# A change to a kernel

A Trainium2 kernel in raw Bass. Each change is traced through the code before it is run; then its result is given, and at the end why.

## The inputs

From the reference program:

~~~python
kernel_name = 'mk_conv_attn_hybrid_d4_conv_nhwc768_r4_7e69f8'
~~~

The reference program's inputs, by name, type and shape:

~~~text
x: float32 [8, 16, 16, 192]
L0_conv_qkv_w: float32 [192, 576]
L0_conv_qkv_b: float32 [576]
L0_conv_proj_w: float32 [192, 192]
L0_conv_proj_b: float32 [192]
L0_conv_rel_pos_h: float32 [27, 16]
L0_conv_rel_pos_w: float32 [27, 16]
L0_conv_norm1_w: float32 [192]
L0_conv_norm1_b: float32 [192]
L0_conv_norm2_w: float32 [192]
L0_conv_norm2_b: float32 [192]
L0_conv_fc1_w: float32 [192, 768]
L0_conv_fc1_b: float32 [768]
L0_conv_fc2_w: float32 [768, 192]
L0_conv_fc2_b: float32 [192]
L1_conv_w_qkv: float32 [192, 576]
L1_conv_b_qkv: float32 [576]
L1_conv_w_proj: float32 [192, 192]
L1_conv_b_proj: float32 [192]
L1_conv_rel_pos_h: float32 [63, 16]
L1_conv_rel_pos_w: float32 [63, 16]
L2_attn_W_kqv: float32 [192, 576]
L2_attn_b_kqv: float32 [576]
L2_attn_W_proj: float32 [192, 192]
L2_attn_b_proj: float32 [192]
L2_ffn_router_w: float32 [8, 192]
L2_ffn_w1: float32 [8, 512, 192]
L2_ffn_w2: float32 [8, 192, 512]
L3_attn_w_qkv: float32 [192, 576]
L3_attn_w_out: float32 [192, 192]
L3_attn_b_out: float32 [192]
L3_ffn_w_router: float32 [4, 192]
L3_ffn_gamma1: float32 [192]
L3_ffn_beta1: float32 [192]
L3_ffn_w1: float32 [1344, 192]
L3_ffn_b1: float32 [1344]
L3_ffn_w2: float32 [384, 960]
L3_ffn_b2: float32 [384]
~~~

## The kernel

This version passes the check below. Parts that the changes do not touch are left out, as marked.

~~~python
from contextlib import ExitStack
import numpy as np
import concourse.bass as bass
from concourse import mybir
F32 = mybir.dt.float32
BF16 = mybir.dt.bfloat16
ALU = mybir.AluOpType
ACT = mybir.ActivationFunctionType
AX = mybir.AxisListType
B, HH, WW, D = 8, 16, 16, 192
NTOK = HH * WW
HEADS, HD = 12, 16
QUADS, QH = 3, 4
IMGS = 2
TURNS = B // IMGS
T = IMGS * NTOK
TT = T // 128
# ... lines 18 to 20 left out
RR = 16
INNER = WS * WS
EDGE = NTOK - INNER
BLOCK = NPAD // 2
EB = 2 * WS
MLP = 4 * D
NM = MLP // 128
E2, I2 = 8, 512
EARLY = 5
E3 = 4
CAP = NTOK // 2
SEGS = [(0, 24), (24, 48), (48, 96), (96, 192)]
MASKED = -1e30
VW = 2 * HD
WL = 2 * QUADS * 128 + D
class Attn:
    def __init__(self, name, scale, rel=0, pad=False, causal=False):
        self.name, self.scale, self.rel, self.pad, self.causal = name, scale, rel, pad, causal
        kinds = ("pads", "full") if pad else ("full",)
        self.units = [(kind, 2 * s + k) for s in range(QUADS) for kind in kinds for k in range(2)]
        self.per = 2 * len(kinds)
        self.lag = 5 if pad else 3
L0 = Attn("l0", HD ** -0.5, rel=WS, pad=True)
L1 = Attn("l1", HD ** -0.5, rel=HH)
L2 = Attn("l2", HD ** -0.5, causal=True)
L3 = Attn("l3", D ** -0.5)
L4 = Attn("l4", HD ** -0.5)
# ... lines 48 to 58 stand in the diff
WITH_B2_HIDDEN = "SchShTShcWhScTScSVTScSVScV"
WITH_B2_NEXT = "ScnSnTSncWnScTScSVTScSVScV"
class Signals:
    def __init__(self, nc, ctx, loop, names, per):
        self.sem = {n: ctx.enter_context(nc.semaphore(f"{loop}_{n}")) for n in names}
        self.per = {n: per.get(n, 1) for n in names}
        self.made = dict.fromkeys(names, 0)
class Port:
    def __init__(self, signals):
        self.s = signals
        self.seen = dict.fromkeys(signals.sem, 0)
        self.base = dict(self.seen)
        self.stage(0, 0)
        self.starting = True
    def stage(self, turn, coming=None, rounds=0, looping=False):
        self.turn, self.coming, self.rounds, self.looping = turn, coming, rounds, looping
        self.starting = False
        self.seen["dve_step"] = 0
    def next(self, name, n=1):
        self.seen[name] += n
        return self.s.sem[name], self.rounds * self.s.per[name] + self.seen[name]
    def passed(self, name, n):
        self.seen[name] += n
    def mark(self):
        self.base = dict(self.seen)
    def behind(self, name, n):
        return self.base[name] + n > self.seen[name]
# ... lines 86 to 96 left out
NAMES = ["dve_step", "var_ready", "rstd_ready", "gvar_ready", "grstd_ready", "rows_ready", "turned", "xt_ready",
         "xt0_ready", "xt1_ready", "q01_mm", "q2k0_mm", "k12_mm", "v_mm", "q01_ready", "q2k0_ready", "k12_ready",
         "v_ready", "rel_mm", "rel_ready", "strips_ready", "packed", "n_var", "n_rstd", "n_rows", "n_turned", "n_xt0",
         "n_xt1", "sc_mm", "max_done", "neg_mm", "shift_done", "st_mm", "exp_done", "pv_mm", "at_ready", "back_mm",
         "div_done", "proj_mm", "fc1_mm", "h_ready", "fc2_mm", "stat_ready", "stat_mm", "gate_mm", "gate_in",
         "gate_exp", "turn_end", "waited"]
NAMES_B = ["dve_step", "pool_step", "var_ready", "rstd_ready", "rows_ready", "y_normed", "y_ready", "xg_ready", "turned", "xt_ready",
           "q01_mm", "q2k0_mm", "k12_mm", "v_mm", "q01_ready", "q2k0_ready", "k12_ready", "v_ready",
           "n_var", "n_rstd", "n_rows", "n_turned", "n_xt", "n_q01_mm", "n_q2k0_mm", "n_k12_mm", "n_v_mm", "n_q01_ready",
           "n_q2k0_ready", "n_k12_ready", "n_v_ready", "sc_mm", "max_done", "neg_mm", "shift_done", "st_mm", "exp_done",
           "pv_mm", "at_ready", "back_mm", "div_done", "proj_mm", "ffn2_mm", "fc1_mm", "h_ready", "gate_mm", "gate_in",
           "gate_exp", "choice_in", "choice_mm", "side_free", "turn_end", "waited"]
def play(plan, attend, **sides):
    at = dict.fromkeys("STVW", 0)
    for piece in plan:
# ... lines 112 to 114 left out
        elif sides[piece] is not None:
# ... lines 116 to 121 left out
def round_a(q, run, jobs, more):
    first, a1, a2, a3 = jobs
    run(q, L0, 1, WITH_A1_L0, c=a1(q, 0))
    run(q, L1, 0, WITH_A1_L1, c=a1(q, 1))
    run(q, L1, 1, WITH_A2, c=a2(q, 0))
    run(q, L2, 0, WITH_A2, c=a2(q, 1))
    run(q, L2, 1, WITH_A3_L2, c=a3(q, 0), n=first(q, 0) if more else None)
    if more:
        run(q, L0, 0, WITH_A3_L0, c=a3(q, 1), n=first(q, 1))
# ... lines 131 to 135 left out
    for im in range(IMGS):
# ... lines 137 to 152 left out
def by_window(z, packed):
# ... lines 154 to 156 left out
    for hs, ws, at in parts:
        n = (hs.stop - hs.start) * (ws.stop - ws.start)
        if len(z.shape) == 2:
            out.append((z.rearrange("p (h w) -> p h w", h=HH)[:, hs, ws],
                        packed[:, at:at + n].rearrange("p (h w) -> p h w", h=hs.stop - hs.start)))
        else:
            out.append((z.rearrange("p s (h w) -> p s h w", h=HH)[:, :, hs, ws],
                        packed[:, :, at:at + n].rearrange("p s (h w) -> p s h w", h=hs.stop - hs.start)))
    return out
def program(nc, a, out, per):
    with ExitStack() as ctx:
# ... lines 168 to 176 left out
        xt = sb("xt", CH + 1, 2, T)
# ... lines 178 to 210 left out
        ties = sb("ties", 128, 2, NTOK)
# ... lines 212 to 223 left out
        hid2 = zone[:, 0:8 * T].rearrange("p (m t) -> p m t", m=8)
# ... lines 225 to 256 left out
        ident = sb("ident", 128, 128)
# ... lines 258 to 263 left out
        ps = ctx.enter_context(nc.psum_tensor("ps", [128, 8, 512], F32))
# ... lines 265 to 271 left out
        sm = Signals(nc, ctx, "m", ["dve_step", "var_ready", "rstd_ready", "rows_ready", "turned", "xt0_ready",
# ... lines 273 to 275 left out
        loads_qkv = [(ident[:, :], a["ident"]), (cols[:, :, :], a["cols"]), (one16[:, :], a["one16"]), (wts["l0"], a["lw0"])]
# ... lines 277 to 282 left out
        loads_b = [(lw2[:, :, :, :], a["lwb"]), (gb3[:, :, :], a["gb3"]), (ties[:, :, :], a["ties"])]
# ... lines 284 to 289 left out
        @block.sync
        def _(sp):
            tokens = a["x"].rearrange("(t p) d -> p t d", p=128)
            sp.dma_start(xall[:, 0:TT, :], tokens[:, 0:TT, :]).then_inc(ld_x, 16)
            for dst, src in loads_qkv:
                sp.dma_start(dst, src).then_inc(ld_qkv, 16)
            for dst, src in loads_rel:
                sp.dma_start(dst, src).then_inc(ld_rel, 16)
            for dst, src in loads_rest:
                sp.dma_start(dst, src).then_inc(ld_rest, 16)
            sp.dma_start(xall[:, TT:, :], tokens[:, TT:, :]).then_inc(ld_x_rest, 16)
            for dst, src in loads_b:
                sp.dma_start(dst, src).then_inc(ld_b, 16)
            sp.wait_ge(sa.sem["proj_mm"], (TURNS - 1) * 3 * IMGS + 2 * IMGS)
            sp.dma_start(moe1, a["moe1"]).then_inc(ld_moe, 16)
            sp.dma_start(moe2[:, 0:EARLY], a["moe2"][:, 0:EARLY]).then_inc(ld_moe, 16)
            sp.wait_ge(sa.sem["proj_mm"], TURNS * 3 * IMGS)
            sp.dma_start(moe2[:, EARLY:], a["moe2"][:, EARLY:]).then_inc(ld_late, 16)
            sp.wait_ge(sm.sem["turn_end"], TURNS)
            for dst, src in loads_ffn:
                sp.dma_start(dst, src).then_inc(ld_ffn, 16)
            with sp.Fori(0, TURNS) as t:
                sp.wait_ge(sbb.sem["turn_end"], (t + 1) * IMGS)
                sp.dma_start(out.rearrange("(t p) d -> p t d", p=128)[:, bass.ds(t * TT, TT), :],
                             turn_x(t)).then_inc(stored, 16)
            sp.wait_ge(stored, 16 * TURNS)
        @block.tensor
# ... lines 317 to 325 stand in the diff
                    for j in range(2):
                        r0 = 32 * (2 * (i % 2) + j)
                        r, rr = slice(r0, r0 + 32), slice(r0, r0 + 32)
                        if kind == "pads":
                            o = ps[:, j, 0:NPAD]
                            if at == 0:
                                last = mm(o, qb[r, im, s, 128:NTOK], kpad[r, s, :], True, False)
                            else:
                                last = mm(o, relt[rr, im, s, 128:NTOK], epad[rr, :], False, True)
                            continue
                        half = at // 2 if l.rel else at
                        hs = slice(half * 128, half * 128 + 128)
                        o = ps[:, j, half * NTOK:(half + 1) * NTOK]
                        if l.causal:
                            last = pe.matmul(ps[:, j, half * 128:half * 256 + 128], qb[r, im, s, hs],
                                             kb[r, im, s, 0:128 + 128 * half], start=False, stop=True,
                                             skip_group_check=True)
                        elif l.rel and at % 2:
                            last = mm(o, relt[rr, im, s, hs], es[l.name][rr, :], False, True)
                        else:
                            last = mm(o, qb[r, im, s, hs], kb[r, im, s, :], True, not l.rel)
                    return last
                def second_scores(unit, at):
                    kind, i = unit
                    s = i // 2
                    for j in range(2):
                        r0 = 32 * (2 * (i % 2) + j)
                        r, rr = slice(r0, r0 + 32), slice(r0, r0 + 32)
                        half = at // 2 if l.rel else at
                        if kind == "pads":
                            ks = slice(half * BLOCK, (half + 1) * BLOCK)
                            o = ps[0:BLOCK, 2 + j, half * EDGE:(half + 1) * EDGE]
                            if at % 2 == 0:
                                last = mm(o, kpad[r, s, ks], qm[r, s, INNER:], True, False)
                            else:
                                last = mm(o, epad[rr, ks], relt[rr, im, s, INNER:], False, True)
# ... lines 362 to 367 left out
                        elif l.rel and at % 2:
                            last = mm(o, es[l.name][rr, hs], relt[rr, im, s, :], False, True)
                        else:
                            last = mm(o, kb[r, im, s, hs], qm[r, s, :], True, not l.rel)
                    return last
                def masks(front, back):
                    wide = [128, 2, 128]
                    for j in range(2):
                        if front is not None:
                            pe.matmul(ps[:, j, :].rearrange("p (f k) -> p f k", f=2)[:, :, 0:128], ident16[:, :],
                                      tri16[:, :].unsqueeze(1).to_broadcast(wide), start=True, stop=False,
                                      skip_group_check=True)
                        if back is not None:
                            pe.matmul(ps[:, 2 + j, :].rearrange("p (f k) -> p f k", f=2)[:, :, 0:128], tri16[:, :],
                                      ident16[:, :].unsqueeze(1).to_broadcast(wide), start=True, stop=False,
                                      skip_group_check=True)
                def scores(k):
# ... lines 385 to 387 left out
                    if front and k and q.behind("max_done", k):
                        pe.wait_ge(*q.to("max_done", k))
                    if back:
                        if q.behind("shift_done", b // l.per + 1):
                            pe.wait_ge(*q.to("shift_done", b // l.per + 1))
                        if b and q.behind("exp_done", b):
                            pe.wait_ge(*q.to("exp_done", b))
# ... lines 395 to 400 left out
                            last = first_scores(front, at)
                            if at == parts1 - 1:
                                last.then_inc(*q.adds("sc_mm"))
                        if at < parts2:
                            last = second_scores(back, at)
                            if at == parts2 - 1:
                                last.then_inc(*q.adds("st_mm"))
                def shift(s):
                    if q.behind("max_done", l.per * (s + 1)):
                        pe.wait_ge(*q.to("max_done", l.per * (s + 1)))
                    for half in range(2):
                        last = pe.transpose(ps[:, 5, half * 128:half * 128 + 128], neg[:, s % 2, half, :], ident[:, :])
                    last.then_inc(*q.adds("neg_mm"))
                def values(s):
                    if q.behind("exp_done", l.per * (s + 1)):
                        pe.wait_ge(*q.to("exp_done", l.per * (s + 1)))
                    bank, t0 = (4, s * NTOK) if s < 2 else (5, NTOK)
                    for k in range(2):
                        c0 = 128 * k if l.causal else 0
                        for j in range(QH):
                            last = mm(ps[32 * j:32 * j + 32, bank, t0 + c0:t0 + NTOK], vb[:, im, k, s * QH + j, :],
                                      pk[:, (2 * s + j // 2) % 4, j % 2, k, 0:NTOK - c0], k == 0, k == 1)
                        if l.pad and k == 0:
                            for block in range(2):
                                for j in range(QH):
                                    mm(ps[32 * j:32 * j + 32, bank, t0 + INNER:t0 + NTOK], vpad[:, s * QH + j, :],
# ... lines 427 to 437 stand in the diff
                            if l.rel:
                                pe.wait_ge(*q.next("strips_ready"))
                            if l.pad:
                                pe.wait_ge(*q.next("packed"))
                                pe.wait_ge(const_ready, 1)
                            q.mark()
                        scores(k)
                    elif kind == "T":
                        shift(k)
                    elif kind == "W":
# ... lines 448 to 453 stand in the diff
                return piece
            def run(q, l, im, plan, **sides):
                play(plan, paired(q, l, im), **sides)
            def flip(q, z, im):
                for c in range(2):
                    for i in range(2):
                        last = pe.transpose(ps[0:CH + 1, 6 + c, i * 128:(i + 1) * 128],
                                            z[:, 2 * im + i, c * CH:c * CH + CH + 1], ident[:, :])
                last.then_inc(*q.adds("turned"))
            def quad_b(l, xi, s, bank, at):
                for c in range(2):
                    last = mm(ps[:, bank, at:at + NTOK], wts[l.name][:, c, s * 128:(s + 1) * 128], xi[:, c, :],
                              c == 0, c == 1)
                return last
            def value_rows(l, xi, bank):
                for i in range(2):
                    for c in range(2):
                        last = mm(ps[:, bank, i * D:(i + 1) * D], xi[:, c, i * 128:(i + 1) * 128],
                                  wts[l.name][:, c, 768:768 + D], c == 0, c == 1)
                return last
            def qkv_a(q, l, im):
                xi = xt[:, :, im * NTOK:(im + 1) * NTOK]
                xk = xp if l.pad else xi
                quad_b(l, xi, 0, 6, 0)
                quad_b(l, xi, 1, 6, NTOK).then_inc(*q.adds("q01_mm"))
                yield
                quad_b(l, xi, 2, 7, 0)
                quad_b(l, xk, 3, 7, NTOK).then_inc(*q.adds("q2k0_mm"))
                yield
                pe.wait_ge(*q.next("q01_ready"))
                quad_b(l, xk, 4, 6, 0)
                quad_b(l, xk, 5, 6, NTOK).then_inc(*q.adds("k12_mm"))
                yield
                pe.wait_ge(*q.next("q2k0_ready"))
                value_rows(l, xk, 7).then_inc(*q.adds("v_mm"))
                yield
                if l.rel:
                    rwt = relw[l.name]
                    if l.pad:
                        pe.wait_ge(ld_rel, 16 * len(loads_rel))
# ... lines 494 to 499 stand in the diff
                            last = pe.matmul(o[:, :, k, :], rwt[:, 0, at % l.rel, :], qi[:, :, at, :],
                                             start=k == 0, stop=True, skip_group_check=True)
                        last.then_inc(*q.adds("rel_mm"))
# ... lines 503 to 508 stand in the diff
                            last = pe.matmul(o[:, :, :, k], rwt[:, 1, at % l.rel, :], qi[:, :, :, at],
                                             start=k == 0, stop=True, skip_group_check=True)
                        last.then_inc(*q.adds("rel_mm"))
                        yield
            def first_a(q, im):
                yield
                yield
                pe.wait_ge(*q.next("n_rows"))
                rows_in = 2 * (1 - im)
                for c in range(2):
                    for i in range(2):
                        last = pe.transpose(ps[0:CH + 1, 6 + c, i * 128:(i + 1) * 128],
                                            xn[:, rows_in + i, c * CH:c * CH + CH + 1], ident[:, :])
                last.then_inc(*q.adds("n_turned"))
                yield
                pe.wait_ge(*q.next("n_xt0"))
                pe.wait_ge(*q.next("n_xt1"))
                yield from qkv_a(q, L0, im)
            def project(q, l, im):
                for i in range(2):
                    t0 = im * NTOK + i * 128
                    for c in range(2):
                        last = mm(ps[:, 6, i * D:(i + 1) * D], xt[:, c, t0:t0 + 128], wp[:, LAYERS.index(l), c, :],
# ... lines 532 to 537 stand in the diff
                for i in range(2):
                    t0 = im * NTOK + i * 128
                    for c in range(2):
                        last = mm(ps[:, 6, i * n:(i + 1) * n], xt[0:CH, c, t0:t0 + 128], w[:, c, :], c == 0, c == 1)
                last.then_inc(*q.adds("gate_mm"))
                yield
# ... lines 544 to 550 stand in the diff
                pe.wait_ge(*q.next("xt0_ready"))
                pe.wait_ge(*q.next("xt1_ready"))
                for k, bank in enumerate((6, 7, 6)):
                    if k == 2:
                        pe.wait_ge(*q.next("h_ready"))
                    for m in (2 * k, 2 * k + 1):
                        for c in range(2):
                            last = mm(ps[:, bank, m % 2 * NTOK:(m % 2 + 1) * NTOK], fc1[:, c, m * 128:(m + 1) * 128],
                                      xi[:, c, :], c == 0, c == 1)
                    last.then_inc(*q.adds("fc1_mm"))
                    yield
                pe.wait_ge(*q.next("h_ready"))
                for i in range(2):
                    o = ps[:, 7, i * D:(i + 1) * D]
                    mm(o, ones[0:1, :], fc2b[:, :], True, False)
                    for m in range(NM):
                        if i == 0 and m == 4:
                            pe.wait_ge(*q.next("h_ready"))
                        last = mm(o, hid[:, m, i * 128:(i + 1) * 128], fc2[:, m, :], False, m == NM - 1)
                    if i:
                        last.then_inc(*q.adds("fc2_mm"))
                    yield
                pe.wait_ge(*q.next("rows_ready"))
                flip(q, x, im)
                yield
                pe.wait_ge(*q.next("stat_ready"))
                mm(ps[0:CH, 6, NTOK:NTOK + 2], ggrp[:, :], gst[:, 0, :]).then_inc(*q.adds("stat_mm"))
                yield
                pe.wait_ge(*q.next("stat_ready"))
# ... lines 580 to 592 stand in the diff
                yield from qkv_a(q, L2, im)
# ... lines 594 to 600 stand in the diff
                pe.wait_ge(*q.next("gate_in"))
                yield
            def first_b(q, im):
                t_bank, q01_bank, q2k0_bank, k12_bank, v_bank = (0, 1, 2, 3, 2) if im else (2, 3, 2, 0, 1)
                yield
                yield
                pe.wait_ge(*q.next("n_rows"))
                for c in range(2):
                    for i in range(2):
                        at = c * NTOK + i * 128
                        last = pe.transpose(ps[0:CH + 1, t_bank, at:at + 128], xn[:, 2 * im + i, c * CH:c * CH + CH + 1],
                                            ident[:, :])
                last.then_inc(*q.adds("n_turned"))
                yield
                pe.wait_ge(*q.next("n_xt"))
                quad_b(L3, xp, 0, q01_bank, 0)
                quad_b(L3, xp, 1, q01_bank, NTOK).then_inc(*q.adds("n_q01_mm"))
                yield
                if im:
                    pe.wait_ge(*q.next("n_q01_ready"))
                    yield
                quad_b(L3, xp, 2, q2k0_bank, 0)
                quad_b(L3, xp, 3, q2k0_bank, NTOK).then_inc(*q.adds("n_q2k0_mm"))
                yield
                if not im:
                    pe.wait_ge(*q.next("n_q01_ready"))
                    pe.wait_ge(*q.next("n_q2k0_ready"))
# ... lines 628 to 638 left out
            def hidden_b(q, im):
                xi = xt[:, :, im * NTOK:(im + 1) * NTOK]
                for k, bank in enumerate((2, 3, 2)):
                    if k == 2:
                        pe.wait_ge(*q.next("h_ready"))
                    for m in (2 * k, 2 * k + 1):
                        for c in range(2):
                            last = mm(ps[:, bank, m % 2 * NTOK:(m % 2 + 1) * NTOK], ffn1[:, c, m * 128:(m + 1) * 128],
# ... lines 647 to 651 left out
            def back(q, im, free):
# ... lines 653 to 655 left out
                elif free:
                    pe.wait_ge(*q.next(free))
                pe.wait_ge(*q.next("at_ready"))
                for i in range(2):
                    for s in range(QUADS):
                        last = pe.transpose(ps[:, 6 + i, s * 128:(s + 1) * 128], ou[:, s, i * 128:(i + 1) * 128],
                                            ident[:, :])
# ... lines 663 to 668 left out
            def chain_b1(q, im):
                yield from back(q, im, "after qkv" if im else "side_free")
                yield from project(q, L3, im)
                pe.wait_ge(*q.next("rows_ready"))
                flip(q, lx, im)
                yield
                yield from gate_logits(q, rout[:, :, E2:E2 + E3], im)
                pe.wait_ge(*q.next("choice_in"))
                pe.sem_inc(*q.adds("waited"))
                for e in range(E3):
                    for half in range(2):
                        at = (e % 2) * NTOK + half * 128
                        last = pe.transpose(ps[:, 6 + e // 2, at:at + 128],
                                            p4[:, half, e:e + 1].to_broadcast([128, 128]), ident[:, :])
# ... lines 683 to 687 left out
                for half in range(2):
                    for e in range(E3):
                        for k in range(3):
                            last = mm(ps[:, 6, half * E3 + e:half * E3 + e + 1], ahead[:, e, 2 * k + half, :],
# ... lines 692 to 710 left out
            def chain_b2(q, im):
                yield from back(q, im, "side_free" if im else "after qkv")
                h = hids[im]
                for i in range(2):
                    o = ps[:, 6, i * D:(i + 1) * D]
                    rows_i = slice(i * 128, (i + 1) * 128)
                    for m in range(4):
                        mm(o, h[:, m, rows_i], ffn2[:, m, 0, :], m == 0, False)
                    yield
                    for m in range(4, NM):
                        mm(o, h[:, m, rows_i], ffn2[:, m, 0, :], False, False)
                    for c in range(2):
                        t0 = im * NTOK + i * 128
                        last = mm(o, xt[:, c, t0:t0 + 128], ffn2a[:, c, 0, :], False, c == 1)
# ... lines 725 to 739 left out
            mm(ps[:, 0, 0:E2], ones[:, :], imp[:, :]).then_inc(imp_mm, 1)
            def over(q):
                pe.wait_ge(*q.next("rows_ready"))
                for c in range(2):
                    n = CH + c
                    for i in range(TT):
                        last = pe.transpose(ps[0:n, c, i * 128:(i + 1) * 128], xn[:, i, c * CH:c * CH + n],
                                            ident[:, :])
                    last.then_inc(*q.adds("turned"))
            def up(q, e):
                for m in range(4):
                    if e:
                        pe.wait_ge(*q.next("h_ready"))
                    for c in range(2):
                        last = mm(ps[:, m, :], moe1[:, c, e, m * 128:(m + 1) * 128], xt[0:CH, c, :],
                                  c == 0, c == 1)
                    last.then_inc(*q.adds("fc1_mm"))
            def down(q, e, more):
# ... lines 758 to 765 left out
                for i in range(TT):
                    o = ps[:, 4 + 2 * (e % 2) + i // 2, (i % 2) * D:(i % 2 + 1) * D]
                    for m in range(4):
                        last = mm(o, hid2[:, 4 * (e % 2) + m, i * 128:(i + 1) * 128], moe2[:, e, m, :],
# ... lines 770 to 802 left out
        def _(act):
            def paired(q, l):
                n = len(l.units)
                def exponents(b):
                    kind, i = l.units[b]
                    if q.behind("st_mm", b + 1):
                        act.wait_ge(*q.to("st_mm", b + 1))
                    if i >= 4:
                        if q.behind("pv_mm", (i - 4) // 2 + 1):
# ... lines 812 to 815 left out
                    elif l.causal:
# ... lines 817 to 821 left out
                    act.activation(dst, src, ACT.Exp).then_inc(*q.adds("exp_done"))
                def piece(kind, k):
# ... lines 824 to 828 left out
                    elif kind == "V" and k == QUADS - 1:
                        act.wait_ge(*q.to("pv_mm", QUADS))
                        quads01 = ps[:, 4, :].rearrange("p (s t) -> p s t", s=2)
                        quad2 = ps[:, 5, NTOK:T].rearrange("p (s t) -> p s t", s=1)
# ... lines 833 to 866 left out
                yield
                if l.rel:
                    for half in range(2):
                        if not l.pad:
                            act.wait_ge(*q.next("rel_mm"))
                            act.activation(relt[:, im, :, half * 128:(half + 1) * 128],
                                           ps[:, 6 + half, 0:QUADS * 128].rearrange("p (s t) -> p s t", s=QUADS),
                                           ACT.Copy).then_inc(*q.adds("rel_ready"))
                        yield
                    q.passed("rel_mm", 4 if l.pad else 2)
                    yield
                    yield
            def keep_xt0(q, im, w):
                return act.activation(xt[0:CH, 0, im * NTOK:(im + 1) * NTOK], ps[0:CH, 6, 0:NTOK], ACT.Identity,
                                      scale=cols[0:CH, 0, w:w + 1], bias=cols[0:CH, 0, w + 1:w + 2])
            def first_a(q, im):
                yield
                yield
                act.wait_ge(*q.next("n_turned"))
                keep_xt0(q, im, 0)
                for z, packed in by_window(ps[0:CH, 6, 0:NTOK], xp[0:CH, 0, :]):
                    ins = act.activation(packed, z, ACT.Identity, scale=cols[0:CH, 0, 0:1], bias=cols[0:CH, 0, 1:2])
                ins.then_inc(*q.adds("n_xt0"))
                yield
                yield from qkv_a(q, L0, im)
            def chain_a1(q, im):
                yield
# ... lines 894 to 899 stand in the diff
                for k, bank in enumerate((6, 7, 6)):
                    act.wait_ge(*q.next("fc1_mm"))
                    act.activation(hid[:, 2 * k:2 * k + 2, :].rearrange("p m t -> p (m t)"), ps[:, bank, :],
                                   ACT.Gelu).then_inc(*q.adds("h_ready"))
                    yield
                yield
                yield
# ... lines 907 to 912 stand in the diff
                yield
                yield from qkv_a(q, L1, im)
            def chain_a2(q, im):
                yield
# ... lines 917 to 928 stand in the diff
                yield
                yield from gate_exp(q, im)
                yield
            def first_b(q, im):
                t_bank, q01_bank, q2k0_bank, k12_bank, v_bank = (0, 1, 2, 3, 2) if im else (2, 3, 2, 0, 1)
                yield
                yield
                act.wait_ge(*q.next("n_turned"))
                act.activation(xp[:, :, :], ps[0:CH + 1, t_bank, :].rearrange("p (c t) -> p c t", c=2), ACT.Copy)\
                    .then_inc(*q.adds("n_xt"))
                yield
                act.wait_ge(*q.next("n_q01_mm"))
                act.activation(q3[:, im, 0:2, :].rearrange("p s t -> p (s t)"), ps[:, q01_bank, :], ACT.Copy)\
                    .then_inc(*q.adds("n_q01_ready"))
                yield
                if im:
                    yield
                act.wait_ge(*q.next("n_q2k0_mm"))
                act.activation(q3[:, im, 2, :], ps[:, q2k0_bank, 0:NTOK], ACT.Copy)
                keys(L3, k3[:, im, 0, :], ps[:, q2k0_bank, NTOK:T]).then_inc(*q.adds("n_q2k0_ready"))
                yield
                if not im:
                    yield
                act.wait_ge(*q.next("n_k12_mm"))
                keys(L3, k3[:, im, 1:3, :].rearrange("p s t -> p (s t)"), ps[:, k12_bank, :])\
                    .then_inc(*q.adds("n_k12_ready"))
# ... lines 955 to 966 left out
            def chain_b1(q, im):
# ... lines 968 to 973 left out
                yield from gate_exp(q, im)
# ... lines 975 to 1033 left out
        def _(pool):
# ... lines 1035 to 1043 left out
            def chain_b1(q, im):
# ... lines 1045 to 1047 left out
                g3 = gb3[:, :, :].unsqueeze(2).to_broadcast([128, 2, 2, D])
# ... lines 1049 to 1104 left out
        def _(dve):
# ... lines 1106 to 1131 left out
            def divide(q):
# ... lines 1133 to 1136 left out
                dve.tensor_tensor(att[:, :, 0:D].rearrange("p i (h d) -> p i h d", h=HEADS), z[:, :, :, 0:HD],
                                  rsum[:, :, :].unsqueeze(3).to_broadcast([128, 2, HEADS, HD]),
                                  ALU.mult).then_inc(*q.adds("div_done"))
            def position_sums(q, l, im):
                if l.pad and q.starting and im == 0:
                    dve.wait_ge(ld_rel, 16 * len(loads_rel))
                    dve.tensor_copy(tri16[:, :], tri[:, :])
                    dve.tensor_copy(ident16[:, :], ident[:, :])
                    dve.tensor_scalar(kpad, kpad, L0.scale, one16[:, 0:1], ALU.mult, ALU.add).then_inc(const_ready, 1)
                def put(z, at, n, w):
                    dst = relt[:, im, :, at:at + n * w].rearrange("p s (h w) -> p s h w", h=n)
                    row = winrow[:, at:at + n * w].rearrange("p (h w) -> p h w", h=n)
                    return dve.tensor_tensor(dst, z, row.unsqueeze(1).to_broadcast([128, QUADS, n, w]), ALU.add)
# ... lines 1150 to 1183 left out
            def qkv_a(q, l, im):
# ... lines 1185 to 1191 left out
                if l.rel:
                    yield from position_sums(q, l, im)
            def paired(q, l, im):
                qb = bufs[l.name][0]
                n = len(l.units)
                def row_max(u):
                    if q.behind("sc_mm", u + 1):
# ... lines 1199 to 1218 left out
                def shift(s):
                    if q.behind("neg_mm", s + 1):
# ... lines 1221 to 1223 left out
                def piece(kind, k):
# ... lines 1225 to 1229 left out
                    elif kind == "T":
# ... lines 1231 to 1246 left out
            def probabilities(q, n, im):
# ... lines 1248 to 1252 left out
                dve.tensor_tensor(gl[:, i2, 0:n], lg, gm[:, i2].unsqueeze(2).to_broadcast([128, 2, n]),
# ... lines 1254 to 1259 left out
                return gs[:, i2].unsqueeze(2).to_broadcast([128, 2, n])
# ... lines 1261 to 1272 left out
            def query_key(l, query, key, bank):
                dve.tensor_copy(query, bank[:, 0:NTOK])
                return dve.tensor_scalar(key, bank[:, NTOK:T], l.scale, one16[:, 0:1], ALU.mult, ALU.add)
            def normalise(q, part, im, src, dst, to=None):
                dve.wait_ge(*q.next(("rstd_ready", "n_rstd")[part]))
                to = im if to is None else to
                for i in range(2):
                    k = 2 * im + i
                    ins = dve.tensor_scalar(dst[:, 2 * to + i, 0:D], src[:, k, 0:D], mvs[:, part, k, 0:1],
                                            rstds2[:, part, k:k + 1], ALU.subtract, ALU.mult)
                return ins
            def first_a(q, im):
                dve.sem_inc(*q.adds("waited"))
                moments(q, 1, im, turn_x(q.coming), 1e-5)
                yield
                dve.sem_inc(*q.adds("waited"))
                normalise(q, 1, im, turn_x(q.coming), xn, 1 - im).then_inc(*q.adds("n_rows"))
                yield
                dve.wait_ge(*q.next("n_turned"))
                keep_xt1(im, 0)
                for z, packed in by_window(ps[0:CH + 1, 7, 0:NTOK], xp[:, 1, :]):
                    ins = dve.tensor_scalar(packed, z, cols[:, 1, 0:1], cols[:, 1, 1:2], ALU.mult, ALU.add)
                ins.then_inc(*q.adds("n_xt1"))
                yield
                yield from qkv_a(q, L0, im)
            def chain_a1(q, im):
                divide(q)
# ... lines 1300 to 1307 stand in the diff
                keep_xt1(im, 2).then_inc(*q.adds("xt1_ready"))
                yield
                for _ in range(4):
                    yield
                residual(q, "fc2_mm", 7, im).then_inc(*q.adds("rows_ready"))
                yield
                dve.wait_ge(*q.next("turned"))
                for c in range(2):
                    ins = dve.bn_stats(stats[0:CH, c, :], ps[0:CH, 6 + c, 0:NTOK])
                ins.then_inc(*q.adds("dve_step"))
                dve.wait_ge(*q.own("dve_step"))
                for c in range(2):
                    ins = dve.bn_aggr(mv[0:CH, c, :], stats[0:CH, c, :])
                ins.then_inc(*q.adds("dve_step"))
                dve.wait_ge(*q.own("dve_step"))
                dve.tensor_copy(gst[:, 0, :], mv[0:CH, 0:2, 0]).then_inc(*q.adds("stat_ready"))
                yield
                gmean, gvar = ps[0:CH, 6, NTOK:NTOK + 2], ps[0:CH, 6, NTOK + 2:NTOK + 4]
                dve.wait_ge(*q.next("stat_mm"))
                dve.tensor_tensor(gbi[0:CH, :], gst[:, 0, :], gmean, ALU.subtract).then_inc(*q.adds("dve_step"))
                dve.wait_ge(*q.own("dve_step"))
                dve.tensor_tensor(gbi[0:CH, :], gbi[0:CH, :], gbi[0:CH, :], ALU.mult).then_inc(*q.adds("dve_step"))
                dve.wait_ge(*q.own("dve_step"))
                dve.tensor_tensor(gst[:, 1, :], gbi[0:CH, :], mv[0:CH, 0:2, 1], ALU.add).then_inc(*q.adds("stat_ready"))
# ... lines 1332 to 1337 stand in the diff
                dve.scalar_tensor_tensor(out=gbi[0:CH, :], in0=gmean, scalar=-1.0, in1=gsc[0:CH, :],
                                         op0=ALU.mult, op1=ALU.mult).then_inc(*q.adds("stat_ready"))
                dve.wait_ge(*q.next("stat_ready", 3))
                dve.tensor_scalar(xt[:, 1, im * NTOK:(im + 1) * NTOK], ps[0:CH + 1, 7, 0:NTOK],
                                  gsc[:, 1:2], gbi[:, 1:2], ALU.mult, ALU.add).then_inc(*q.adds("xt1_ready"))
# ... lines 1343 to 1359 stand in the diff
                yield from qkv_a(q, L2, im)
            def chain_a3(q, im):
# ... lines 1362 to 1368 stand in the diff
                r = probabilities(q, E2, im)
                dve.tensor_tensor(pall[:, bass.ds(q.turn * TT + 2 * im, 2), :], ge[:, 2 * im:2 * im + 2, :], r,
                                  ALU.mult).then_inc(*q.adds("turn_end"))
                yield
                yield
            def first_b(q, im):
                dve.sem_inc(*q.adds("waited"))
                moments(q, 1, im, turn_x(q.coming), 1e-5)
                yield
                dve.sem_inc(*q.adds("waited"))
                normalise(q, 1, im, turn_x(q.coming), xn).then_inc(*q.adds("n_rows"))
                yield
                yield
                yield
                if im:
                    yield
                yield
                if not im:
                    yield
                yield
                yield
                yield
            def hidden_b(q, im):
                for _ in range(4):
                    yield
            def chain_b1(q, im):
                i2 = slice(2 * im, 2 * im + 2)
# ... lines 1396 to 1400 left out
                normalise(q, 0, im, x, lx).then_inc(*q.adds("rows_ready"))
                dve.wait_ge(*q.next("rows_ready"))
# ... lines 1403 to 1409 left out
                dve.tensor_tensor(gl[:, i2, 0:E3], lg, gm[:, i2].unsqueeze(2).to_broadcast([128, 2, E3]),
# ... lines 1411 to 1417 left out
                r = gs[:, i2].unsqueeze(2).to_broadcast([128, 2, E3])
# ... lines 1419 to 1421 left out
                for e in range(E3):
# ... lines 1423 to 1425 left out
                    dve.scalar_tensor_tensor(out=ahead[:, e, 0:2, :], in0=row, scalar=p4[:, 0, e:e + 1],
                                             in1=ties[:, 0, :], op0=ALU.is_le, op1=ALU.mult)
                    dve.scalar_tensor_tensor(out=ahead[:, e, 2, :], in0=row[:, 0:128], scalar=p4[:, 0, e:e + 1],
                                             in1=ties[:, 1, 128:NTOK], op0=ALU.is_lt, op1=ALU.mult)
                    dve.scalar_tensor_tensor(out=ahead[:, e, 3, :], in0=row[:, 128:NTOK],
                                             scalar=p4[:, 1, e:e + 1], in1=ties[:, 0, 0:128],
                                             op0=ALU.is_le, op1=ALU.mult)
                    ins = dve.scalar_tensor_tensor(out=ahead[:, e, 4:6, :], in0=row, scalar=p4[:, 1, e:e + 1],
                                                   in1=ties[:, 1, :], op0=ALU.is_lt, op1=ALU.mult)
# ... lines 1435 to 1450 left out
                for e, (c0, c1) in enumerate(SEGS):
                    ins = dve.tensor_tensor(xg[:, i2, c0:c1], yb[:, i2, c0:c1],
                                            sel[:, :, e:e + 1].to_broadcast([128, 2, c1 - c0]), ALU.mult)
# ... lines 1454 to 1460 left out
            def chain_b2(q, im):
# ... lines 1462 to 1471 left out
                for e, (c0, c1) in enumerate(SEGS):
                    ins = dve.tensor_tensor(yb[:, i2, c0:c1],
                                            ps[:, 6, 0:2 * D].rearrange("p (i d) -> p i d", i=2)[:, :, c0:c1],
                                            gate[:, im, :, e:e + 1].to_broadcast([128, 2, c1 - c0]), ALU.mult)
# ... lines 1476 to 1522 left out
            ob = order[:, :].unsqueeze(1).to_broadcast([128, TT, E2])
# ... lines 1524 to 1526 left out
            def gates(q):
# ... lines 1528 to 1531 left out
                for k in range(2):
                    dve.tensor_reduce(gm[:, :], cw[:, :, :], AX.X, ALU.max).then_inc(*q.adds("dve_step"))
                    dve.wait_ge(*q.own("dve_step"))
                    gmb = gm[:, :].unsqueeze(2).to_broadcast([128, TT, E2])
# ... lines 1536 to 1552 left out
                dve.tensor_tensor(cw[:, :, :], cw[:, :, :],
                                   rrun[:, :].unsqueeze(1).to_broadcast([128, TT, E2]), ALU.mult)\
# ... lines 1555 to 1560 left out
                dve.tensor_tensor(cw[:, :, :], cw[:, :, :],
                                   gs[:, :].unsqueeze(2).to_broadcast([128, TT, E2]), ALU.mult)\
                                       .then_inc(*q.adds("dve_step"))
                dve.wait_ge(*q.own("dve_step"))
            def experts(q, more):
# ... lines 1566 to 1568 left out
                for e in range(E2):
# ... lines 1570 to 1577 left out
                    if more and e == 3:
                        norm(q, range(TT), turn_x(q.coming), xn, 1e-5, "rows_ready")
# ... lines 1580 to 1585 left out
            norm(q, range(TT), turn_x(0), xn, 1e-5, "rows_ready")
# ... lines 1587 to 1646 left out
def constants():
# ... lines 1648 to 1669 left out
    ties = np.stack([np.hstack([i[:, None] < i[None, :], all_ones]),
                     np.hstack([all_ones, i[:, None] > i[None, :]])], 1).astype(np.float32)
    return {"es0": strips(e0), "es1": strips(e1), "epad": strips(epad), "winrow": strips(winrow),
            "one16": one16, "ties": ties, "tri": np.where(i[None, :] > i[:, None], MASKED, 0).astype(np.float32),
            "ident": np.eye(128, dtype=np.float32),
            "ggrp": np.where(c[:, None] == c[None, :], 1 / 6, 0).astype(np.float32)}
def kernel(**inputs):
    import concourse.bacc as bacc
    from concourse.bass_utils import run_bass_kernel_spmd as run
# ... lines 1679 to 1690 left out
    w1t = i["L3_ffn_w1"].T
# ... lines 1692 to 1701 left out
    for n, name in enumerate(("norm1_w", "norm1_b", "norm2_w", "norm2_b")):
        cols[0:CH, :, n] = i["L0_conv_" + name].reshape(2, CH).T
# ... lines 1704 to 1710 left out
    a["rout"] = np.concatenate([by_chunk(i["L2_ffn_router_w"].T), by_chunk(i["L3_ffn_w_router"].T)], 2)
# ... lines 1712 to 1714 left out
    w2t = i["L3_ffn_w2"].T.reshape(MLP + D, 2, D)
# ... lines 1716 to 1727 left out
~~~

## The check

Each version is built for the chip and then run in the instruction-level simulator with its race detector on. The run must end, and the outputs must be finite and agree with the reference within bounds. A version can fail by a data race, a semaphore race, a deadlock, NaN or inf, wrong values, a read of memory that it has not written, or a refusal by the build. The simulator fills memory that was never written with NaN and refuses most reads of bytes that still belong to an earlier tile.

## Change 1, to the kernel above

~~~diff
--- before.py
+++ after.py
@@ -48,11 +48,11 @@
 LAYERS = L0, L1, L2, L3
 PAIRS = 6
 START_A = "SnSnSnSnTSnSnSnSnTSnSnVSnSTSSVSSSV"
-WITH_A1_L0 = "ScScScScTScccScScScTScScVScScTScScVScScScVc"
-WITH_A1_L1 = "ScScTScScTScccScVcTScSVcScVcccccccc"
-WITH_A2 = "ScScTScSTScSVTcScSVcScV"
-WITH_A3_L2 = "ScnSncTScSTScSVTcScnSVnSnVnnnnnn"
-WITH_A3_L0 = "ScnSncScScTScScnSSnTSnSnVSnSnTSnSnVSnSSV"
+WITH_A1_L0 = "ScScScSWTcScScScScTScScVcScScTWScVSWWcScScScccVccc"
+WITH_A1_L1 = "ScScWTScSWTcScWScccVcTcScScVcScWVcWWcccccccc"
+WITH_A2 = "ScScWTScSWWTcSWcWSVTcScScVcScV"
+WITH_A3_L2 = "ScSncWTScSWWTcSWcWSVTcnSccSnVnSnVnnnnnn"
+WITH_A3_L0 = "ScnScnScSWTcScScSccSnTSnSnVSnSnTSnSnVSnSnSV"
 PLAIN = "SSTSSTSSVTSSVSV"
 WITH_B1_NEXT = "nSncSncTSncnWWnScWTScSVTcSncSVScnVcnWcc"
 WITH_B1_HIDDEN = "nScnhSchTSchWWhScWTScSVTcSncWSVScnVcnWcc"
@@ -317,9 +317,12 @@
         def _(pe):
             def mm(o, w, m, start=True, stop=True):
                 return pe.matmul(o, w, m, start=start, stop=stop)
+            def fill(o):
+                mm(o, ident[:, :], ties[:, 0, :])
             def paired(q, l, im):
                 qb, kb, vb = bufs[l.name]
                 n = len(l.units)
+                valued = []
                 def first_scores(unit, at):
                     kind, i = unit
                     s = i // 2
@@ -427,11 +430,12 @@
                                        pkp[:, (2 * s + j // 2) % 4, j % 2, block, :], False, False)
                     last.then_inc(*q.adds("pv_mm"))
                 def warm():
-                    if q.behind("exp_done", n):
-                        o = ps[:, 4, NTOK:T]
+                    if len(valued) < 2:
+                        fill(ps[:, 4, NTOK:T])
+                    elif len(valued) == 2:
+                        fill(ps[:, 5, NTOK:T])
                     else:
-                        o = ps[:, 2, 0:NTOK]
-                    mm(o, ident[:, :], ties[:, 0, :])
+                        fill(ps[:, 2, 0:NTOK])
                 def piece(kind, k):
                     if kind == "S":
                         if k == 0:
@@ -448,6 +452,7 @@
                         warm()
                     else:
                         values(k)
+                        valued.append(k)
                         if k == QUADS - 1:
                             q.ended(("max_done", "exp_done"), n)
                             q.ended(("shift_done",), QUADS)
@@ -494,6 +499,7 @@
                     qi = (qn if l.pad else qt[:, im]).rearrange("p s (h w) -> p s h w", h=HH)
                     for half in range(2):
                         pe.wait_ge(*q.next("v_ready" if half else "k12_ready"))
+                        fill(ps[:, 6 + half, 0:NTOK])
                         o = ps[:, 6 + half, 0:QUADS * 128].rearrange("p (s h w) -> p s h w", s=QUADS, h=8)
                         for k in range(8):
                             at = 8 * half + k
@@ -503,6 +509,7 @@
                         yield
                     for half in range(2):
                         pe.wait_ge(*q.next("rel_ready"))
+                        fill(ps[:, 6 + half, 0:NTOK])
                         o = ps[:, 6 + half, 0:QUADS * 128].rearrange("p (s h w) -> p s h w", s=QUADS, h=HH)
                         for k in range(8):
                             at = 8 * half + k
@@ -532,6 +539,10 @@
                                   c == 0, c == 1)
                 last.then_inc(*q.adds("proj_mm"))
                 yield
+            def normed(q):
+                yield
+                yield
+                pe.wait_ge(*q.next("rows_ready"))
             def gate_logits(q, w, im):
                 n = w.shape[2]
                 pe.wait_ge(*q.next("xt_ready"))
@@ -544,7 +555,7 @@
             def chain_a1(q, im):
                 yield from back(q, im, None)
                 yield from project(q, L0, im)
-                pe.wait_ge(*q.next("rows_ready"))
+                yield from normed(q)
                 flip(q, xn, im)
                 yield
                 xi = xt[:, :, im * NTOK:(im + 1) * NTOK]
@@ -580,13 +591,14 @@
                 mm(ps[0:CH, 6, NTOK + 2:NTOK + 4], ggrp[:, :], gst[:, 1, :]).then_inc(*q.adds("stat_mm"))
                 q.passed("stat_ready", 1)
                 yield
+                yield
                 pe.wait_ge(*q.next("xt0_ready"))
                 pe.wait_ge(*q.next("xt1_ready"))
                 yield from qkv_a(q, L1, im)
             def chain_a2(q, im):
                 yield from back(q, im, "after qkv" if im else None)
                 yield from project(q, L1, im)
-                pe.wait_ge(*q.next("rows_ready"))
+                yield from normed(q)
                 flip(q, xn, im)
                 yield
                 pe.wait_ge(*q.next("xt_ready"))
@@ -594,7 +606,7 @@
             def chain_a3(q, im):
                 yield from back(q, im, None if im else "after qkv")
                 yield from project(q, L2, im)
-                pe.wait_ge(*q.next("rows_ready"))
+                yield from normed(q)
                 flip(q, xn, im)
                 yield
                 yield from gate_logits(q, rout[:, :, 0:E2], im)
@@ -894,6 +906,8 @@
                 keep_xt(q, im)
                 yield
                 yield
+                yield
+                yield
                 act.wait_ge(*q.next("turned"))
                 keep_xt0(q, im, 2).then_inc(*q.adds("xt0_ready"))
                 yield
@@ -907,6 +921,7 @@
                 q.passed("turned", 1)
                 yield
                 yield
+                yield
                 act.wait_ge(*q.next("stat_ready", 3))
                 act.activation(xt[0:CH, 0, im * NTOK:(im + 1) * NTOK], ps[0:CH, 6, 0:NTOK], ACT.Identity,
                                scale=gsc[0:CH, 0:1], bias=gbi[0:CH, 0:1]).then_inc(*q.adds("xt0_ready"))
@@ -917,12 +932,16 @@
                 keep_xt(q, im)
                 yield
                 yield
+                yield
+                yield
                 keep_xt(q, im)
                 yield
                 yield from qkv_a(q, L2, im)
             def chain_a3(q, im):
                 yield
                 keep_xt(q, im)
+                yield
+                yield
                 yield
                 yield
                 keep_xt(q, im)
@@ -1300,8 +1319,10 @@
                 yield
                 q.passed("turned", 1)
                 yield
+                yield
                 first_residual(q, im)
                 moments(q, 0, im, x, 1e-5)
+                yield
                 normalise(q, 0, im, x, xn).then_inc(*q.adds("rows_ready"))
                 yield
                 dve.wait_ge(*q.next("turned"))
@@ -1332,6 +1353,7 @@
                 yield
                 dve.wait_ge(*q.next("stat_mm"))
                 dve.tensor_scalar(ve[0:CH, 0:2], gvar, 1e-5, None, ALU.add).then_inc(*q.adds("gvar_ready"))
+                yield
                 dve.wait_ge(*q.next("grstd_ready"))
                 dve.tensor_copy(gsc[0:CH, :], rstd[0:CH, 0:2]).then_inc(*q.adds("dve_step"))
                 dve.wait_ge(*q.own("dve_step"))
@@ -1343,17 +1365,19 @@
                 yield
                 yield from qkv_a(q, L1, im)
             def later_norm(q, im, keep):
+                yield
                 residual(q, "proj_mm", 6, im).then_inc(*q.adds("dve_step"))
                 dve.wait_ge(*q.own("dve_step"))
                 if keep:
                     dve.tensor_copy(image_x(q.turn, im), x[:, 2 * im:2 * im + 2, 0:D])
                 moments(q, 0, im, x, 1e-5)
+                yield
                 normalise(q, 0, im, x, xn).then_inc(*q.adds("rows_ready"))
             def chain_a2(q, im):
                 divide(q)
                 yield
                 yield
-                later_norm(q, im, False)
+                yield from later_norm(q, im, False)
                 yield
                 yield
                 q.passed("turned", 2)
@@ -1362,7 +1386,7 @@
                 divide(q)
                 yield
                 yield
-                later_norm(q, im, True)
+                yield from later_norm(q, im, True)
                 yield
                 yield
                 q.passed("turned", 2)
~~~

### Trace

1. The diff, hunk by hunk.
 - Plan strings: the WITH_A1, WITH_A2 and WITH_A3 plans get new orders, more `c` pieces and, except the last part of some, `W` pieces.
 - PE `fill(o)`: a matmul of `ident` with `ties[:, 0, :]`. `valued` is a list per run.
 - `warm`: target is bank 4 columns 256:512, then bank 5 columns 256:512, then bank 2 columns 0:256.
 - `values` piece: appends to `valued`.
 - PE `qkv_a`: a `fill` of bank 6 or 7, columns 0:256, ahead of each of the four relative-position groups.
 - `normed`: two yields, then the `rows_ready` wait, in chains a1, a2 and a3. Chain a1 gets one more yield before `xt0_ready`.
 - ACT: matching yields in a1 (two and one), a2 (two) and a3 (two).
 - DVE: yields in a1 around `first_residual`, `normalise` and `grstd_ready`. `later_norm` becomes a generator with two yields.

2. Piece counts. Old WITH_A1_L0 has 4+3+3+2+2+2+3+1 = 20 `c`. The new one has 3+1+4+2+1+2+1+1+5+3 = 23. Chain a1 gains 2+1 yields on PE, 2+1 on ACT and 3 on DVE (after `q.passed("turned", 1)`, before `normalise`, before `grstd_ready`). The counts agree. The S count is 4+4+2+2+1+1+3 = 17 = 12 units + lag 5. New WITH_A1_L1 has 23 `c` and 9 S = 6 + 3. Chains a2 and a3 gain two yields on each of the three engines. Both callers of `later_norm` use `yield from`, so its body runs. This closes.

3. `fill` in bank 6/7: does it destroy live data or has_written state? It follows the same wait as the group it precedes: `v_ready`/`k12_ready` in the first loop, `rel_ready` in the second. The group's first matmul has `start=k == 0`, which on this chip clears the bits of the bank over the quadrants written. The matmuls for k = 1..7 then find clear bits on their own columns and overwrite. The eight slices cover all 384 columns, so whatever the fill left in 0:256 is replaced. TensorE matmuls complete in program order by the Trainium skill's TensorE page. For PSUM this closes.

4. `warm` in bank 4 at the head of a run: ACT may still be reading `ps[:, 4, :]` of the previous run (`quads01`). In WITH_A1_L0 the first `W` stands after three `c`. The first `c` enters `back`, which has `pe.wait_ge(*q.next("at_ready"))` before its transposes. In A1_L1, A2 and A3_L2 at least one `c` also precedes the first `W`. The printed wait closes it as far as the lines shown go; the start of `back` is left out.

5. `warm` in bank 5 with two values done: DVE reads the shift transposes in bank 5, columns 0:256. A fill in the same bank during that read would collide. In WITH_A1_L0, `...TWScVSWWc`: the W straight after the third T has `len(valued) == 1` and goes to bank 4. The S before `WW` is the 14th, so k = 13, b = 13 - 5 = 8, and `scores` waits on `shift_done` 8//4+1 = 3 when it is still behind. All three shifts are thus read out. In WITH_A1_L1 the third T is followed by two S: the 8th has b = 7 - 3 = 4, which waits on 4//2+1 = 3, and the W after the 9th S is later. This closes.

6. `warm` in bank 2 with three values done: ACT's exponents read banks 2 and 3. `values(2)` waits for `exp_done` = l.per*3, which is all n units, so no reader remains. This closes. The bit clearing in bank 4 before `values(1)` hits no open group, since `values(0)` is complete.

7. The source operand `ties`. Who writes it and when? `loads_b = [..., (ties[:, :, :], a["ties"])]`, issued by `sp.dma_start(dst, src).then_inc(ld_b, 16)`. That loop follows the loads for x, qkv, rel and rest, and the second x load. Its completion is counted on `ld_b` alone.

8. Who reads `ties` first now? Before the change the A plans had no `W`, and START_A has none. On PE the only reader of `ties` among the printed lines was `warm`, reached by the B plans. After the change START_A's `n` pieces run `first_a`, then `qkv_a(q, L0, im)`. There `l.rel` and `l.pad` hold, and the path is:
 `pe.wait_ge(ld_rel, 16 * len(loads_rel))`
 `pe.wait_ge(*q.next("k12_ready"))`
 `fill(ps[:, 6 + half, 0:NTOK])`
 The fill with half = 0 is the first PE read of `ties[:, 0, :]`, in the very first layer.

9. Does any of those waits imply `ld_b`? `ld_rel` counts only the loads in `loads_rel`. `k12_ready` comes from an evacuation of bank 6, behind `n_xt0`/`n_xt1`, `n_rows` and the x load. DVE's own wait in `position_sums` is also on `ld_rel`. None counts `ld_b`. Could the queue order cover it? No: `ties` is issued later than `loads_rel`, and the Trainium skill's DMA page says two DMAs through the same engine are not ordered and that the completion semaphore is the only ordering. An early `ld_b` wait on PE could stand only in left-out lines; the diff adds none, and the printed load order serves phase B last.

10. Effect on values: if the DMA has not landed, `ties` may hold NaN, and a product of it in bank 6 would be NaN. By step 3 all those columns are overwritten, and the outputs of `warm` are scratch. So final values stay sound, and the fault is the access itself. The SP write of `ties` and the PE read of the same SBUF bytes have nothing between them, whether the transfer lands before, during or after the read. An unwritten read is the same fault seen on one timing only.

11. `ident` in the fill comes with `loads_qkv`, needed already for the transposes, so it closes. Shapes: `ident` 128x128 and `ties[:, 0, :]` 128x256 give 256 fp32 columns, within one bank, and the operands are legal for TensorE.

12. Weighing. The yields, plan counts and PSUM targets hold. The fault is `fill` reading `ties` in phase A while its load is guarded only by `ld_b`. The lack of ordering exists on every schedule, so a data race on SBUF is the forecast, ahead of a report of an unwritten or NaN read, which depends on the DMA's timing. The remaining doubt is an unseen early wait on `ld_b`.

Verdict before the run: it fails with a data race (chance of passing: 12 in 100).

### Result

The version read memory that it had not written, or went out of bounds.

~~~text
RuntimeError: Attempt to read data for sbuf tensor ties (id: 44) accessed memory that's uninitialized
~~~

## Trying a fix

Steps 8 and 9 found this: the uninitialized sbuf tensor ties (id: 44) is the operand of `fill`, reached after `ld_rel` alone. The run shows step 10's early timing. PE needs the whole `ld_b` count once, before its first fill; later fills and `warm` follow it.

~~~diff
--- before.py
+++ after.py
@@ -497,4 +497,5 @@
                     if l.pad:
                         pe.wait_ge(ld_rel, 16 * len(loads_rel))
+                        pe.wait_ge(ld_b, 16 * len(loads_b))
                     qi = (qn if l.pad else qt[:, im]).rearrange("p s (h w) -> p s h w", h=HH)
                     for half in range(2):
~~~

The full count covers every DMA in `loads_b`, including `ties`, and precedes PE's first `fill`. SP issues that list without an earlier wait on an engine, so the new wait makes no cycle. No list or count changes. What remains is a second fault that this read hid: a bank race from `warm` or `fill`, or a wait misplaced by the new yields in lines left out. Chance of passing: 85 in 100.

The patched version passed the check.

The run confirms that the full `ld_b` count ahead of the first `fill` removes the early read; the patched version was not run on a chip. The patch cures the fault. `ties` shares `ld_b` with `lw2` and `gb3`, so only the full count shows that it has landed, and the first relative-position groups now wait for all three loads. "reached after `ld_rel` alone" is false: `k12_ready` is waited for too, though neither counts `ties`.

## Why change 1 failed

The check's own rule decides the case: no read of memory that the version has not written. The Trainium skill's DMA page adds that only the full completion semaphore shows that data has landed. On a chip (not run) the read would be unordered too. However, the printed groups overwrite the filled columns after `start=k == 0`, so the stale product should reach no output. Before the change the printed A plans had no `W`.

The trace in hindsight. Steps 7 to 9 reached the cause. Step 12 misjudged the report. Step 10 had named an unwritten read as "the same fault seen on one timing only", but step 12 ranked the race first because "The lack of ordering exists on every schedule". It was assumed that the missing edge would be reported before the missing data.

The printed order of loads spoke against that. `ties` is the last entry of `loads_b`, behind `loads_rest` and `xall[:, TT:, :]`, which is 1536 tokens × 192 × 4 bytes = 1,179,648 bytes. The waits that the trace lists ahead of the first fill need neither of those. An early read was the likelier first event, and the check lists it as its own failure.

Step 8 also places the first fill in START_A's `n` pieces. That plan already holds `S` pieces for L0, which need queries and keys, so an earlier `qkv_a` probably ran before it, in lines left out. The cause is the same, and the patched version has the `ld_b` wait inside `qkv_a`, so it covers that call too. Step 9's "the printed load order serves phase B last" is also wrong as to `loads_b`: SP issues `moe1`, `moe2` and `loads_ffn` after `loads_b`. That does not touch the cause.

The piece counts in step 2 hold on recount.

To carry over. When filler or warm-up work moves to an earlier phase, check which load semaphore covers each operand it reads. If that load is queued well behind the loads the reader waits for, expect an unwritten read before a reported race, even when the result is scratch.
